# A change to a kernel

A Trainium2 kernel in raw Bass. Each change is traced through the code before it is run; then its result is given, and at the end why.

## The kernel

This version passes the check below. Parts that the changes do not touch are left out, as marked.

~~~python
import concourse.bass as bass
from concourse import mybir
from contextlib import ExitStack
def gnn_program(nc, x, src, dst, edge_attr, edge_time, We1, be1, We2, be2, Wt, bt, Wn1, bn1, Wn2, bn2,
                Wr0, br0, Wo0, Wr1, br1, Wo1, out):
    f32, bf16, i32 = mybir.dt.float32, mybir.dt.bfloat16, mybir.dt.int32
    ALU, ACT, AX = mybir.AluOpType, mybir.ActivationFunctionType, mybir.AxisListType
    P = 128
    N, F = x.shape
    E, CH = edge_attr.shape
    NT = -(-N // P)
    NP = NT * P
    WN = P
    NWIN = NP // WN
    TPG = 4
    GE = TPG * P
    NG = -(-E // GE)
    LAST = E - GE
    REPEATED = NG * GE - E
    U = 4
    assert NG % U == 0 and F == P
    HALVES = 2
    CT = 7
    NCH = NT // CT
    CN = CT * P
    BR = 4
    NODE_ROUND = NG // U - 2 - (NCH - 2) * BR
    LAG = 5
    VT = 4
    assert NCH * CT == NT and NCH == 7 and NODE_ROUND > NCH + 2
    TAIL = N - (NT - 1) * P
    EPS = 1e-5
    NOWHERE = float(1 << 20)
    NPH = 3
    table = [nc.dram_tensor(f"table{i}", (NP, F), f32, kind="Internal").ap() for i in range(NPH)]
    ctx = ExitStack()
    with ctx:
        def sb(name, shape, dt=f32):
            return ctx.enter_context(nc.sbuf_tensor(name, shape, dt))
        def bank(name):
            return ctx.enter_context(nc.psum_tensor(name, [P, 512], f32))
        def sem(name):
            return ctx.enter_context(nc.semaphore(name))
        we1, we2 = sb("we1", [CH, P]), sb("we2", [P, P])
        wn1, wn2 = sb("wn1", [P, 2, P]), sb("wn2", [P, P])
        wr = [sb("wr0", [P, P]), sb("wr1", [P, P])]
        wo = [sb("wo0", [P, P]), sb("wo1", [P, P])]
        cols = sb("cols", [P, 4])
        be1_c, be2_c, wt_c, bt_c = (cols[:, i:i + 1] for i in range(4))
        bias_rows = sb("bias_rows", [P, NPH, P])
        bn2_row = sb("bn2_row", [1, P])
        ident = sb("ident", [P, P])
        iota = sb("iota", [P, WN])
        win_base = sb("win_base", [P, NWIN])
        ones = sb("ones", [P, P])
        ones16 = sb("ones16", [P, P], bf16)
        acc_a, acc_b, degree = sb("acc_a", [P, NP]), sb("acc_b", [P, NP]), sb("degree", [P, NP])
        acc = [acc_a, acc_b, acc_a]
        x_rows = acc_b[:, :].rearrange("p (t f) -> p t f", f=F)
        own = sb("own", [P, NT, F])
        GC = HALVES * P * TPG
        dst_abs, dst_rel, src_idx = sb("dst_abs", [P, GC]), sb("dst_rel", [P, GC]), sb("src_idx", [P, GC], i32)
        base_row = sb("base_row", [1, HALVES * P], i32)
        flag = sb("flag", [1, 1], i32)
        prep = own[:, 0:4 * HALVES * TPG, :].rearrange("p t f -> p (t f)").rearrange("p (a h e) -> p a h e", a=4, h=HALVES)
        dst_i, src_i = prep[:, 0].bitcast(i32), prep[:, 1].bitcast(i32)
        dst_g, src_g = prep[:, 2], prep[:, 3]
        lo, hi, base, over = (sb(n, [P, HALVES]) for n in ("lo", "hi", "base", "over"))
        over1, over_f = sb("over1", [P, 1]), sb("over_f", [1, 1])
        past_due = sb("past_due", [P, HALVES, NCH - 1])
        due, late = sb("due", [P, HALVES]), sb("late", [P, HALVES])
        diag = sb("diag", [P, HALVES, P])
        ea = sb("ea", [P, U, TPG, CH])
        tsb = sb("tsb", [P, U, GE])
        eaT, h1, tw, efT = sb("eaT", [CH, 2, GE]), sb("h1", [P, 2, GE]), sb("tw", [P, 2, GE]), sb("efT", [P, 2, GE])
        idx = sb("idx", [P, U, TPG], i32)
        rows = sb("rows", [P, U, TPG, F])
        msg = sb("msg", [P, 2, TPG, F])
        onehot = sb("onehot", [P, 2, TPG, WN])
        rel_w = sb("rel_w", [P, TPG])
        xs, fm = sb("xs", [P, 2, CT, F]), sb("fm", [P, 2, CN])
        nm, done_rows = sb("nm", [P, 2, CT, F]), sb("done_rows", [P, 2, CT, F])
        stats, mv = sb("stats", [P, 2, CT, 6]), sb("mv", [P, 2, CT, 2])
        std, rstd, shift = (sb(n, [P, 2, CT]) for n in ("std", "rstd", "shift"))
        eps_c = sb("eps_c", [P, 1])
        B = [bank(f"bank{i}") for i in range(8)]
        ps_t, ps_h, ps_e, ps_z, ps_s, ps_d = B[:6]
        def pair(i):
            return [B[2 * i], B[2 * i + 1]]
        SPAN = [(0, 4), (4, CT)]
        def width(t):
            return (SPAN[t][1] - SPAN[t][0]) * P
        def in_fm(t):
            return slice(SPAN[t][0] * P, SPAN[t][1] * P)
        def as_rows(bank_ap, t):
            return bank_ap[:, 0:width(t)].rearrange("p (t f) -> p t f", f=F)
        s = {n: sem(n) for n in (
            "weights", "src_in", "dst_in", "src_cast", "src_turned", "src_ready", "dst_turned", "bounds", "edge_pads", "first_weights", "consts", "ident_zero", "zeroed", "prep", "prep_pe", "masked", "lists_ready",
            "idx_ready", "t_done", "a_done", "m1_done", "h_done", "m2_done", "sig_done", "b_done", "m3_done",
            "c_done", "r_done", "oh_done", "seg_done", "acc_done", "gen_rel", "gen_oh", "gen_seg", "gen_acc",
            "link", "passed_SP", "passed_Pool", "passed_PE", "passed_DVE", "acc_a_clear", "own_part", "inverse")}
# ... lines 102 to 110 left out
        def wait(eng, semaphore, value):
            if not isinstance(value, int) or value > 0:
                eng.wait_ge(semaphore, value)
        def wait_alone(eng, semaphore, value):
            wait(eng, semaphore, value)
            if not isinstance(value, int):
                eng.sem_inc(s["passed_" + str(eng.engine).split(".")[-1]], 1)
        def over_chunks(eng, step):
            for c in range(2):
                step(c, c, 0)
            with eng.Fori(1, NCH // 2) as i:
                for u in range(2):
                    step(2 * i + u, u, i)
            step(NCH - 1, (NCH - 1) % 2, (NCH - 1) // 2)
        def over_chunks_unrolled(eng, step):
            for c in range(NCH):
                step(c, c % 2, c // 2)
        def is_chunk(c):
            return not isinstance(c, int) or c < NCH
        def over_steps(eng, step, lags):
            for k in range(2 * U):
                step(k, k % U, k)
            with eng.Fori(2, NG // U) as i:
                for u in range(U):
                    step(i * U + u, u, i)
            for k in range(NG, NG + lags):
                step(k, k % U, k)
        def has(k, lag):
            return not isinstance(k, int) or 0 <= k - lag < NG
        def rows_written(eng, n, c):
            eng.wait_ge(node[n]["rows"], c + 1)
            if n != 1:
                eng.wait_ge(node[n]["rows_v"], c + 1)
        def table_stored(eng, m):
            eng.wait_ge(tables, m + 1)
        def node_blocks(eng, step, first, hook, done):
            def block(c, start, rounds):
                for h in range(2 * U):
                    step((start + h // U) * U + h % U, h % U, start + h // U)
                    hook(c, h)
                if rounds > 2:
                    with eng.Fori(2, rounds) as r:
                        for u in range(U):
                            step((start + r) * U + u, u, start + r)
                done(c)
# ... lines 156 to 159 left out
        def over_steps_and_chunks(eng, step, hook, done, lags):
            for k in range(2 * U):
                step(k, k % U, k)
            with eng.Fori(2, NODE_ROUND) as i:
                for u in range(U):
                    step(i * U + u, u, i)
            node_blocks(eng, step, NODE_ROUND, hook, done)
            for k in range(NG, NG + lags):
                step(k, k % U, k)
        def until_stored(eng, n):
            return lambda c: eng.wait_ge(stored[n + 1][0], 16 * (c + 1))
        block = ctx.enter_context(nc.Block())
        @block.sync
        def _(sp):
            cursor = [0]
            def one(dst_ap, src_ap, semaphore):
                sp.dma_start(dst_ap, src_ap).then_inc(semaphore, 16)
            def load_rows(semaphore, frm, c, u):
                if isinstance(c, int) and c == NCH - 1 and frm.shape[0] < NP:
                    sp.dma_start(xs[:, u, 0:CT - 1, :],
                                 frm[c * CN:c * CN + (CT - 1) * P, :].rearrange("(t p) f -> p t f", p=P)).then_inc(semaphore, 16)
                    sp.dma_start(xs[0:TAIL, u, CT - 1, :], frm[N - TAIL:N, :]).then_inc(semaphore, 16)
                else:
                    sp.dma_start(xs[:, u, :, :],
                                 frm[bass.ds(c * CN, CN), :].rearrange("(t p) f -> p t f", p=P)).then_inc(semaphore, 32)
            def store_rows(m, to, c, u):
                if isinstance(c, int) and c == NCH - 1 and to.shape[0] < NP:
                    sp.dma_start(to[c * CN:c * CN + (CT - 1) * P, :].rearrange("(t p) f -> p t f", p=P),
                                 done_rows[:, u, 0:CT - 1, :]).then_inc(stored[m][u], 16)
                    sp.dma_start(to[N - TAIL:N, :], done_rows[0:TAIL, u, CT - 1, :]).then_inc(stored[m][u], 16)
                else:
                    sp.dma_start(to[bass.ds(c * CN, CN), :].rearrange("(t p) f -> p t f", p=P),
                                 done_rows[:, u, :, :]).then_inc(stored[m][u], 16)
            def load_x(c):
                tiles = CT - (c == NCH - 1)
                sp.dma_start(x_rows[:, c * CT:c * CT + tiles, :],
                             x[c * CN:c * CN + tiles * P, :].rearrange("(t p) f -> p t f", p=P)).then_inc(x_in[c], 16)
            load_x(0)
            one(wn1[:, :, :], Wn1.rearrange("(a k) n -> k a n", a=2), s["first_weights"])
            one(bias_rows[:, 0, :], bn1.rearrange("(a n) -> a n", a=1).to_broadcast((P, P)), s["first_weights"])
            load_x(1)
            sp.wait_ge(s["edge_pads"], 3)
            full = (NG - 1 - P) // 64 * 64
            for to, frm, got in ((src_i, src, "src_in"), (dst_i, dst, "dst_in")):
                one(to[:, 0, :], frm[0:P * GE].rearrange("(q e) -> q e", e=GE), s[got])
                one(to[0:full, 1, :], frm[P * GE:(P + full) * GE].rearrange("(q e) -> q e", e=GE), s[got])
                one(to[full:NG - 1 - P, 1, :], frm[(P + full) * GE:(NG - 1) * GE].rearrange("(q e) -> q e", e=GE), s[got])
                one(to[NG - 1 - P:NG - P, 1, :], frm[LAST:E].rearrange("(q e) -> q e", e=GE), s[got])
                load_x(2 if to is src_i else 3)
            for c in range(4, NCH):
                load_x(c)
            sp.dma_start(x_rows[0:TAIL, NT - 1, :], x[N - TAIL:N, :]).then_inc(x_in[NCH - 1], 16)
            for w, d in ((we1, We1), (we2, We2), (wn2, Wn2), (wr[0], Wr0), (wr[1], Wr1), (wo[0], Wo0), (wo[1], Wo1)):
                one(w[:, :], d, s["weights"])
            for m, v in ((1, br0), (2, br1)):
                one(bias_rows[:, m, :], v.rearrange("(a n) -> a n", a=1).to_broadcast((P, P)), s["weights"])
            one(bn2_row[:, :], bn2.rearrange("(a n) -> a n", a=1), s["weights"])
            for i, v in enumerate((be1, be2, None, bt)):
                one(cols[:, i:i + 1], Wt.rearrange("a n -> n a") if v is None else v.rearrange("(n a) -> n a", a=1), s["weights"])
            def nodes0(c, u, i):
                wait(sp, proj[0]["rows"], c + 1)
                store_rows(0, table[0], c, u)
            over_chunks(sp, nodes0)
            def edges(g, u, i):
                wait(sp, s["t_done"], g - U + 1)
                first = LAST if isinstance(g, int) and g == NG - 1 else g * GE
                sp.dma_start(ea[:, u, :, :], edge_attr[bass.ds(first, GE), :].rearrange("(p j) c -> p j c", j=TPG)).then_inc(ea_in[u], 16)
                wait_alone(sp, s["sig_done"], g - U + 1)
                sp.dma_start(tsb[:, u, :], edge_time[bass.ds(first, GE)].rearrange("(a e) -> a e", a=1).to_broadcast((P, GE))).then_inc(ts_in[u], 16)
            for g in range(U):
                edges(g, g, g)
# ... lines 231 to 233 left out
            def own_loads(m):
                def load_own(c, m=m):
                    wait(sp, proj[m]["rows"], c)
                    load_rows(proj[m]["in0"], table[m], c, 0)
                    if m == 2:
                        load_rows(proj[m]["in1"], table[1], c, 1)
                load_own(0)
                with sp.Fori(1, NCH) as c:
                    load_own(c)
            def store(n, c, u):
                rows_written(sp, n, c)
                store_rows(n + 1, table[n + 1] if n < 2 else out, c, u)
# ... lines 246 to 258 left out
            def sorted_order():
                at = NODE_ROUND + 2
                def rounds(eng_range, start):
                    with sp.Fori(*eng_range) as r:
                        for u in range(U):
                            edges((start + r) * U + u, u, start + r)
# ... lines 265 to 278 left out
                    store(n, NCH - 1, 1)
                    sp.wait_ge(stored[n + 1][0], 16 * (NCH - 1))
                    sp.wait_ge(stored[n + 1][1], 16 * (1 + (n == 2)))
                    sp.sem_inc(tables, 1)
            sp.wait_ge(s["lists_ready"], 1)
            spread = sp.value_load(flag[0:1, 0:1], min_val=0, max_val=1)
            with sp.If(spread == 0):
                sorted_order()
            with sp.Else():
                any_order()
        @block.gpsimd
        def _(pool):
            nc.gpsimd.memset(dst_i[:, 1, :], N).then_inc(s["edge_pads"], 1)
            nc.gpsimd.memset(src_i[:, 1, :], 0).then_inc(s["edge_pads"], 1)
            nc.gpsimd.memset(x_rows[:, NT - 1, :], 0.0).then_inc(s["edge_pads"], 1)
            nc.gpsimd.memset(ident[:, :], 0.0).then_inc(s["ident_zero"], 1)
            pool.wait_ge(s["ident_zero"], 1)
            nc.gpsimd.affine_select(out=ident[:, :], in_=ident[:, :], compare_op=ALU.not_equal, fill=1.0, base=0,
                                    pattern=[[-1, P]], channel_multiplier=1).then_inc(s["consts"], 1)
            nc.gpsimd.memset(ones[:, :], 1.0).then_inc(s["consts"], 1)
            nc.gpsimd.memset(ones16[:, :], 1.0).then_inc(s["consts"], 1)
            nc.gpsimd.iota(iota[:, :], pattern=[[1, WN]], base=0, channel_multiplier=0,
                           allow_small_or_imprecise_dtypes=True).then_inc(s["consts"], 1)
            nc.gpsimd.iota(win_base[:, :], pattern=[[WN, NWIN]], base=0, channel_multiplier=0,
                           allow_small_or_imprecise_dtypes=True).then_inc(s["consts"], 1)
            nc.gpsimd.iota(past_due[:, :, :], pattern=[[P, HALVES], [-BR * U, NCH - 1]], base=1 + LAG - NODE_ROUND * U, channel_multiplier=1,
                           allow_small_or_imprecise_dtypes=True).then_inc(s["consts"], 1)
            nc.gpsimd.memset(eps_c[:, :], EPS).then_inc(s["consts"], 1)
            for a in (acc_a, degree):
                nc.gpsimd.memset(a[:, :], 0.0).then_inc(s["zeroed"], 1)
            pool.wait_ge(s["prep"], 1)
            q = NG - 1 - P
            nc.gpsimd.affine_select(out=dst_g[:, 1, :], in_=dst_g[:, 1, :], compare_op=ALU.is_ge, fill=NOWHERE,
                                    base=GE * 2 * q - REPEATED, pattern=[[1, GE]], channel_multiplier=-GE * 2).then_inc(s["masked"], 1)
            for ph in range(NPH):
                table_stored(pool, ph)
                def group(g, u, i, ph=ph):
                    pool.wait_ge(s["idx_ready"], ph * NG + g + 1)
                    if ph == 0:
                        wait_alone(pool, s["c_done"], g - U + 1)
                    elif not isinstance(g, int) or g >= U:
                        wait_alone(pool, s["seg_done"], ph * NG + g - U + 1)
                    for j in range(TPG):
                        nc.gpsimd.indirect_dma_start(
                            rows[:, u, j, :], None, table[ph][:, :],
                            bass.IndirectOffsetOnAxis(ap=idx[:, u, j:j + 1], axis=0)).then_inc(gathered[u], 16)
# ... lines 325 to 330 left out
        def _(act):
            def stage_idx(ph, g, u, i):
                if not (isinstance(g, int) and g < U):
                    before = ph * (NG // U) + (g // U if isinstance(g, int) else i)
                    act.wait_ge(gathered[u], 16 * TPG * before)
                nc.scalar.copy(idx[:, u, :], src_idx[:, bass.ds(g * TPG, TPG)]).then_inc(s["idx_ready"], 1)
            def turn(m, c, u):
                act.wait_ge(proj[m]["turned"], c + 1)
                wait(act, proj[m]["product"], c - 1 if m == 0 else c)
                for t in range(2):
                    last = nc.scalar.copy(fm[:, u, in_fm(t)], pair(0)[t][:, 0:width(t)])
                last.then_inc(proj[m]["fm"], 1)
            act.wait_ge(s["src_in"], 64)
            nc.scalar.copy(src_g[:, :, :], src_i[:, :, :]).then_inc(s["src_cast"], 1)
            over_chunks(act, lambda c, u, i: turn(0, c, u))
            act.wait_ge(s["weights"], 16 * 14)
            act.wait_ge(s["src_ready"], 1)
            act.wait_ge(s["lists_ready"], 1)
            def step(k, u, i):
                if has(k, 0):
                    stage_idx(0, k, u, i)
                if has(k, 1):
                    g = k - 1
                    act.wait_ge(s["m1_done"], g + 1)
                    wait(act, s["m2_done"], g - 1)
                    nc.scalar.activation(h1[:, (u - 1) % 2, :], ps_h[:, :], ACT.Relu, bias=be1_c).then_inc(s["h_done"], 1)
                if has(k, 2):
                    g = k - 2
                    v = (u - 2) % U
                    use = g // U + 1 if isinstance(g, int) else (i + 1 if u >= 2 else i)
                    act.wait_ge(ts_in[v], 16 * use)
                    wait(act, s["b_done"], g - 1)
                    nc.scalar.activation(tw[:, v % 2, :].rearrange("f (j p) -> f j p", j=TPG),
                                         tsb[:, v, :].rearrange("f (p j) -> f j p", j=TPG),
                                         ACT.Sigmoid, scale=wt_c, bias=bt_c).then_inc(s["sig_done"], 1)
                if has(k, 3):
                    g = k - 3
                    act.wait_ge(s["c_done"], g + 1)
                    m = msg[:, (u - 3) % 2, :, :]
                    nc.scalar.activation(m, m, ACT.Relu).then_inc(s["r_done"], 1)
            def deviations(n, c, v):
                act.wait_ge(node[n]["mv"], c + 1)
                nc.scalar.activation(std[:, v, :], mv[:, v, :, 1], ACT.Sqrt, bias=eps_c[:, :]).then_inc(node[n]["std"], 1)
            def norm(n, c, u, i, next_too=True):
                act.wait_ge(node[n]["shift"], c + 1)
                wait(act, stored[n + 1][u], 16 * i)
                for j in range(VT, CT):
                    last = nc.scalar.activation(done_rows[:, u, j, :], nm[:, u, j, :], ACT.Identity,
                                                scale=rstd[:, u, j:j + 1], bias=shift[:, u, j:j + 1])
                last.then_inc(node[n]["rows"], 1)
                if next_too and is_chunk(c + 1):
                    deviations(n, c + 1, (u + 1) % 2)
            def relu(c, u, i):
                act.wait_ge(node[1]["added"], c + 1)
                wait(act, stored[2][u], 16 * i)
                nc.scalar.activation(done_rows[:, u, :, :], nm[:, u, :, :], ACT.Relu).then_inc(node[1]["rows"], 1)
            def hook_of(n):
                def hook(c, h):
                    if n == 0 and h == 0:
                        act.wait_ge(s["acc_done"], (c * BR + NODE_ROUND) * U - LAG)
                        nc.scalar.copy(fm[:, 0, :], acc_a[:, bass.ds(c * CN, CN)])
                        nc.scalar.copy(fm[0:1, 1, :], degree[0:1, bass.ds(c * CN, CN)]).then_inc(node[0]["lhs"], 1)
                    if n == 1 and h == 3:
                        relu(c, 0, 0)
                    if n != 1 and h == 4:
                        deviations(n, c, 0)
                    if n != 1 and h == 5:
                        norm(n, c, 0, 0, False)
                return hook
            def all_phases(general):
# ... lines 401 to 409 left out
                for ph in (1, 2):
# ... lines 411 to 415 left out
                    def round_(i, ph=ph):
                        for u in range(U):
                            stage_idx(ph, (i + 1) * U + u, u, i + 1)
                        turn(ph, i - 1, 0)
                    round_(1)
                    with act.Fori(2, NCH + 1) as i:
                        round_(i)
                    ahead = NG // U if general else NODE_ROUND + 1
                    with act.Fori(NCH + 2, ahead) as i:
                        for u in range(U):
                            stage_idx(ph, i * U + u, u, i)
                    if not general:
                        def stage(k, u, i, ph=ph):
                            if has(k, 0):
                                stage_idx(ph, k, u, i)
# ... lines 431 to 446 left out
            with act.Else():
                all_phases(True)
        @block.tensor
        def _(pe):
            def transposes(dst_banks, src_of):
                for t in range(2):
                    for j in range(*SPAN[t]):
                        o = (j - SPAN[t][0]) * P
                        last = nc.tensor.transpose(dst_banks[t][:, o:o + P], src_of(j), ident[:, :])
                return last
            pe.wait_ge(s["consts"], 7)
            pe.wait_ge(s["first_weights"], 32)
            def turn(m, c, rows_ap):
                wait(pe, proj[m]["fm"], c)
                transposes(pair(0), rows_ap).then_inc(proj[m]["turned"], 1)
            def product(m, c, u, w):
                pe.wait_ge(proj[m]["fm"], c + 1)
                wait(pe, proj[m]["rows"], c)
                for t in range(2):
                    for j in range(*SPAN[t]):
                        o = (j - SPAN[t][0]) * P
                        last = nc.tensor.matmul(pair(1)[t][:, o:o + P], fm[:, u, j * P:(j + 1) * P], w, start=True, stop=True)
                last.then_inc(proj[m]["product"], 1)
            def turn_lists(lists, banks, signal):
                for h in range(HALVES):
                    for j in range(TPG):
                        v = lists[:, h, :].rearrange("q (p j) -> q j p", j=TPG)[:, j, :]
                        last = nc.tensor.transpose(banks[h][:, j * P:(j + 1) * P], v, ident[:, :])
                last.then_inc(signal, 1)
            def turn_x(c):
                pe.wait_ge(x_in[c], 32 if c == NCH - 1 else 16)
                turn(0, c, lambda j: x_rows[:, c * CT + j, :])
            turn_x(0)
            for c in range(NCH):
                if c + 1 < NCH:
                    turn_x(c + 1)
                product(0, c, c % 2, wn1[:, 0, :])
                if c == 2:
                    pe.wait_ge(s["src_cast"], 1)
                    turn_lists(src_g, [B[4], B[5]], s["src_turned"])
            pe.wait_ge(s["masked"], 1)
            turn_lists(dst_g, [B[6], B[7]], s["dst_turned"])
            pe.wait_ge(s["prep"], 2)
            nc.tensor.transpose(B[0][0:1, 0:P], over1[:, :], ident[:, :])
            for h in range(HALVES):
                nc.tensor.transpose(B[0][0:1, (h + 1) * P:(h + 2) * P], base[:, h:h + 1], ident[:, :])
            for h in range(HALVES):
                last = nc.tensor.matmul(B[1][:, h * P:(h + 1) * P], ones[:, :], diag[:, h, :], start=True, stop=True)
            last.then_inc(s["bounds"], 1)
            pe.wait_ge(s["weights"], 16 * 14)
            pe.wait_ge(s["lists_ready"], 1)
            def segment_sum(ph, k, lag, u, i, general):
                g = k - lag
                v = (u - lag) % U
                seq = ph * NG + g
                if ph == 0:
                    wait_alone(pe, s["r_done"], g + 1)
                    data = msg[:, v % 2, :, :]
                else:
                    use = ph * (NG // U) + (g // U + 1 if isinstance(g, int) else (i + 1))
                    wait_alone(pe, gathered[v], 16 * TPG * use)
                    data = rows[:, v, :, :]
                def window(oh, signal):
                    if ph == 0:
                        for j in range(TPG):
                            half = oh[:, j, :].bitcast(bf16).rearrange("p (n t) -> p t n", t=2)[:, 1, :]
                            nc.tensor.matmul(ps_d[:, 0:WN], ones16[:, :], half, start=(j == 0), stop=(j == TPG - 1))
                    for j in range(TPG):
                        last = nc.tensor.matmul(ps_s[:, 0:WN], data[:, j, :], oh[:, j, :], start=(j == 0), stop=(j == TPG - 1))
                    last.then_inc(signal, 1)
                if general:
                    oh = onehot[:, 0, :, :]
                    with pe.Fori(0, NWIN - 1) as w:
                        pe.wait_ge(s["gen_oh"], seq * NWIN + w + 1)
                        window(oh, s["gen_seg"])
                    pe.wait_ge(s["gen_oh"], seq * NWIN + NWIN)
                    window(oh, s["seg_done"])
                else:
                    pe.wait_ge(s["oh_done"], seq + 1)
                    wait(pe, s["acc_done"], seq)
                    window(onehot[:, v % 2, :, :], s["seg_done"])
            def step_of(general):
                def step(k, u, i):
                    if has(k, 0):
                        use = k // U + 1 if isinstance(k, int) else i + 1
                        pe.wait_ge(ea_in[u], 16 * use)
                        wait_alone(pe, s["a_done"], k)
                        for j in range(TPG):
                            last = nc.tensor.transpose(ps_t[0:CH, j * P:(j + 1) * P], ea[:, u, j, :], ident[:, :])
                        last.then_inc(s["t_done"], 1)
                    if has(k, 1):
                        g = k - 1
                        pe.wait_ge(s["a_done"], g + 1)
                        wait(pe, s["h_done"], g)
                        nc.tensor.matmul(ps_h[:, :], we1[:, :], eaT[:, (u - 1) % 2, :], start=True, stop=True).then_inc(s["m1_done"], 1)
                    if has(k, 2):
                        g = k - 2
                        pe.wait_ge(s["h_done"], g + 1)
                        wait(pe, s["b_done"], g)
                        nc.tensor.matmul(ps_e[:, :], we2[:, :], h1[:, (u - 2) % 2, :], start=True, stop=True).then_inc(s["m2_done"], 1)
                    if has(k, 3):
                        g = k - 3
                        pe.wait_ge(s["b_done"], g + 1)
                        wait(pe, s["c_done"], g)
                        for j in range(TPG):
                            last = nc.tensor.matmul(ps_z[:, j * P:(j + 1) * P], efT[:, (u - 3) % 2, j * P:(j + 1) * P],
                                                    wn1[:, 1, :], start=True, stop=True)
                        last.then_inc(s["m3_done"], 1)
                    if has(k, 4):
                        segment_sum(0, k, 4, u, i, general)
                return step
            def node_products(n):
                def chunk(c, u, i):
                    pe.wait_ge(node[n]["lhs"], c + 1)
                    wait(pe, node[n]["added"], c - 1)
                    for t in range(2):
                        for j in range(*SPAN[t]):
                            o = (j - SPAN[t][0]) * P
                            last = nc.tensor.matmul(pair(u)[t][:, o:o + P], fm[:, u, j * P:(j + 1) * P], wr[n - 1][:, :],
                                                    start=True, stop=True)
                    last.then_inc(node[n]["product"], 1)
                return chunk
            def message_products(c, u, i):
                wait(pe, node[0]["added"], c - 1)
                for t in range(2):
                    for j in range(*SPAN[t]):
                        at = pair(u)[t][:, (j - SPAN[t][0]) * P:(j - SPAN[t][0] + 1) * P]
                        nodes_of = slice(c * CN + j * P, c * CN + (j + 1) * P)
                        nc.tensor.matmul(at, acc_a[:, nodes_of], wn2[:, :], start=True, stop=False)
                        last = nc.tensor.matmul(at, degree[0:1, nodes_of], bn2_row[:, :], start=False, stop=True)
                last.then_inc(node[0]["product"], 1)
            def chunk_products(n, c, u):
                if n > 0 or u == 0:
                    pe.wait_ge(node[n]["lhs"], c + 1)
                for t in range(2):
                    for j in range(*SPAN[t]):
                        at = pair(3)[t][:, (j - SPAN[t][0]) * P:(j - SPAN[t][0] + 1) * P]
                        if n > 0:
                            last = nc.tensor.matmul(at, fm[:, u, j * P:(j + 1) * P], wr[n - 1][:, :], start=True, stop=True)
                            continue
                        if u == 0:
                            sums, degrees = fm[:, 0, j * P:(j + 1) * P], fm[0:1, 1, j * P:(j + 1) * P]
                        else:
                            nodes_of = slice(c * CN + j * P, c * CN + (j + 1) * P)
                            sums, degrees = acc_a[:, nodes_of], degree[0:1, nodes_of]
                        nc.tensor.matmul(at, sums, wn2[:, :], start=True, stop=False)
                        last = nc.tensor.matmul(at, degrees, bn2_row[:, :], start=False, stop=True)
                last.then_inc(node[n]["product"], 1)
            def hook_of(n):
                def hook(c, h):
                    if h == 1:
                        chunk_products(n, c, 0)
                return hook
            def all_phases(general):
                if general:
                    over_steps(pe, step_of(True), 5)
                    pe.wait_ge(s["acc_done"], NG)
                    over_chunks_unrolled(pe, message_products)
# ... lines 605 to 608 left out
                for ph in (1, 2):
                    def step(k, u, i, ph=ph):
                        segment_sum(ph, k, 0, u, i, general)
# ... lines 612 to 614 left out
                    def round_(i, ph=ph, step=step):
                        for u in range(U):
                            step(i * U + u, u, i)
                        pe.wait_ge(proj[ph]["in0"], 32 * i)
                        turn(ph, i - 1, lambda j: xs[:, 0, j, :])
                        product(ph, i - 1, 0, wo[ph - 1][:, :])
                    round_(1)
                    with pe.Fori(2, NCH + 1) as i:
                        round_(i)
                    with pe.Fori(NCH + 1, NG // U if general else NODE_ROUND) as i:
                        for u in range(U):
                            step(i * U + u, u, i)
# ... lines 627 to 629 left out
                    else:
                        node_blocks(pe, step, NODE_ROUND, hook_of(ph), lambda c: None)
                        chunk_products(ph, NCH - 1, 1)
            spread = pe.value_load(flag[0:1, 0:1], min_val=0, max_val=1)
            with pe.If(spread == 0):
                all_phases(False)
            with pe.Else():
                all_phases(True)
        @block.vector
        def _(dve):
            steps = [0]
            def link(ins):
                steps[0] += 1
                ins.then_inc(s["link"], 1)
                dve.wait_ge(s["link"], steps[0])
            def project(m, c, u, before):
# ... lines 646 to 648 left out
                for t in range(2):
                    a, b = SPAN[t]
                    to = done_rows[:, u, a:b, :] if m == 0 else own[:, bass.ds(c * CT + a, b - a), :] if m == 1 else nm[:, 0, a:b, :]
                    last = nc.vector.tensor_tensor(to, as_rows(pair(1)[t], t),
                                                   bias_rows[:, m:m + 1, :].to_broadcast((P, b - a, F)), ALU.add)
                if m == 2:
                    last.then_inc(s["own_part"], 1)
                    dve.wait_ge(s["own_part"], c + 1)
                    dve.wait_ge(proj[2]["in1"], 32 * (c + 1))
                    last = nc.vector.tensor_tensor(own[:, bass.ds(c * CT, CT), :], nm[:, 0, :, :], xs[:, 1, :, :], ALU.add)
                last.then_inc(proj[m]["rows"], 1)
            dve.wait_ge(s["dst_in"], 16 * 4)
# ... lines 661 to 674 left out
            for h in range(HALVES):
                last = nc.vector.tensor_scalar(diag[:, h, :], ident[:, :], base[:, h:h + 1], None, ALU.mult)
            last.then_inc(s["prep"], 1)
            dve.wait_ge(s["first_weights"], 32)
            for c in range(NCH):
                project(0, c, c % 2, c // 2)
                if c == 2:
                    dve.wait_ge(s["src_turned"], 1)
                    for h in range(HALVES):
                        to = src_idx[:, h * P * TPG:(h + 1) * P * TPG].rearrange("p (q j) -> p q j", j=TPG)
                        last = nc.vector.tensor_copy(to, B[4 + h][:, :].rearrange("p (j q) -> p q j", j=TPG))
                    last.then_inc(s["src_ready"], 1)
            dve.wait_ge(s["dst_turned"], 1)
            for h in range(HALVES):
                to = dst_abs[:, h * P * TPG:(h + 1) * P * TPG].rearrange("p (q j) -> p q j", j=TPG)
                last = nc.vector.tensor_copy(to, B[6 + h][:, :].rearrange("p (j q) -> p q j", j=TPG))
            link(last)
            dve.wait_ge(s["bounds"], 1)
            link(nc.vector.tensor_reduce(over_f[:, :], B[0][0:1, 0:P], AX.X, ALU.max))
            nc.vector.tensor_scalar(flag[:, :], over_f[:, :], float(WN), None, ALU.is_ge)
            nc.vector.tensor_copy(base_row[:, :], B[0][0:1, P:(1 + HALVES) * P])
            for h in range(HALVES):
                to, frm = (a[:, h * P * TPG:(h + 1) * P * TPG].rearrange("p (q j) -> p q j", j=TPG) for a in (dst_rel, dst_abs))
                for j in range(TPG):
                    last = nc.vector.tensor_tensor(to[:, :, j], frm[:, :, j], B[1][:, h * P:(h + 1) * P], ALU.subtract)
            last.then_inc(s["lists_ready"], 1)
            dve.wait_ge(s["lists_ready"], 1)
            dve.wait_ge(s["weights"], 16 * 14)
            dve.wait_ge(s["zeroed"], 2)
            def one_hots(seq, cols_ap, v, signal):
                for j in range(TPG):
                    last = nc.vector.tensor_scalar(onehot[:, v, j, :], iota[:, :], cols_ap(j), None, ALU.is_equal)
                last.then_inc(signal, 1)
            def fast_one_hots(ph, g, v):
                wait(dve, s["seg_done"], ph * NG + g - 1)
                one_hots(None, lambda j: dst_rel[:, bass.ds(g * TPG + j, 1)], v % 2, s["oh_done"])
            def fast_add(ph, g, at):
                seq = ph * NG + g
                dve.wait_ge(s["seg_done"], seq + 1)
                wait(dve, s["acc_done"], seq)
                if ph == 0:
                    o = degree[:, bass.ds(at, WN)]
                    nc.vector.tensor_tensor(o, o, ps_d[:, 0:WN], ALU.add)
                o = acc[ph][:, bass.ds(at, WN)]
                nc.vector.tensor_tensor(o, o, ps_s[:, 0:WN], ALU.add).then_inc(s["acc_done"], 1)
            def base_of(g):
                return dve.value_load(base_row[0:1, bass.ds(g, 1)], min_val=0, max_val=NP - WN)
            def all_windows(ph, g):
                seq = ph * NG + g
                def window(w, at, signal, value):
                    nc.vector.tensor_scalar(rel_w[:, :], dst_abs[:, bass.ds(g * TPG, TPG)], win_base[:, bass.ds(w, 1)], None,
                                            ALU.subtract).then_inc(s["gen_rel"], 1)
                    dve.wait_ge(s["gen_rel"], seq * NWIN + w + 1)
                    one_hots(None, lambda j: rel_w[:, j:j + 1], 0, s["gen_oh"])
                    dve.wait_ge(signal, value)
                    if ph == 0:
                        o = degree[:, bass.ds(at, WN)]
                        nc.vector.tensor_tensor(o, o, ps_d[:, 0:WN], ALU.add)
                    o = acc[ph][:, bass.ds(at, WN)]
                    nc.vector.tensor_tensor(o, o, ps_s[:, 0:WN], ALU.add).then_inc(s["gen_acc"], 1)
                    dve.wait_ge(s["gen_acc"], seq * NWIN + w + 1)
                with dve.Fori(0, NWIN - 1) as w:
                    window(w, w * WN, s["gen_seg"], seq * (NWIN - 1) + w + 1)
                window(NWIN - 1, (NWIN - 1) * WN, s["seg_done"], seq + 1)
                dve.sem_inc(s["acc_done"], 1)
            def step_of(general):
                def step(k, u, i):
                    if has(k, 0):
                        dve.wait_ge(s["t_done"], k + 1)
                        wait(dve, s["m1_done"], k - 1)
                        nc.vector.tensor_copy(eaT[:, u % 2, :], ps_t[0:CH, :]).then_inc(s["a_done"], 1)
                    if not general and has(k, 5):
                        fast_add(0, k - 5, base_of(k - 5))
                    if not general and has(k, 3):
                        fast_one_hots(0, k - 3, u - 3)
                    if has(k, 2):
                        g = k - 2
                        dve.wait_ge(s["m2_done"], g + 1)
                        dve.wait_ge(s["sig_done"], g + 1)
                        wait(dve, s["m3_done"], g - 1)
                        nc.vector.scalar_tensor_tensor(out=efT[:, u % 2, :], in0=ps_e[:, :], scalar=be2_c, in1=tw[:, u % 2, :],
                                                       op0=ALU.add, op1=ALU.mult).then_inc(s["b_done"], 1)
                    if has(k, 3):
                        g = k - 3
                        v = (u - 3) % U
                        use = g // U + 1 if isinstance(g, int) else (i + 1 if u == 3 else i)
                        dve.wait_ge(s["m3_done"], g + 1)
                        dve.wait_ge(gathered[v], 16 * TPG * use)
                        wait(dve, s["seg_done"], g - 1)
                        nc.vector.tensor_tensor(msg[:, v % 2, :, :], ps_z[:, :].rearrange("p (j f) -> p j f", j=TPG),
                                                rows[:, v, :, :], ALU.add).then_inc(s["c_done"], 1)
                    if general and has(k, 4):
                        all_windows(0, k - 4)
                return step
            def norm_scale(n, c, u, busy=True):
                dve.wait_ge(node[n]["std"], c + 1)
                nc.vector.reciprocal(rstd[:, u, :], std[:, u, :]).then_inc(node[n]["rstd"], 1)
                dve.wait_ge(node[n]["rstd"], c + 1)
                nc.vector.scalar_tensor_tensor(out=shift[:, u, :], in0=mv[:, u, :, 0], scalar=-1.0, in1=rstd[:, u, :],
                                               op0=ALU.mult, op1=ALU.mult).then_inc(node[n]["shift"], 1)
                if busy:
                    wait(dve, stored[n + 1][u], 16 * (c // 2))
                for j in range(VT):
                    last = nc.vector.tensor_scalar(done_rows[:, u, j, :], nm[:, u, j, :], mv[:, u, j, 0:1], rstd[:, u, j:j + 1],
                                                   ALU.subtract, ALU.mult)
                last.then_inc(node[n]["rows_v"], 1)
            def row_stats(n, c, v):
                wait_alone(dve, node[n]["added"], c + 1)
                for j in range(CT):
                    last = nc.vector.bn_stats(stats[:, v, j, :], nm[:, v, j, :])
                last.then_inc(node[n]["stats"], 1)
            def moments(n, c, v):
                wait_alone(dve, node[n]["stats"], c + 1)
                for j in range(CT):
                    last = nc.vector.bn_aggr(mv[:, v, j, :], stats[:, v, j, :])
                last.then_inc(node[n]["mv"], 1)
            def messages_and_x(c, v, banks):
                dve.wait_ge(node[0]["product"], c + 1)
                for t in range(2):
                    a, b = SPAN[t]
                    last = nc.vector.scalar_tensor_tensor(out=nm[:, v, a:b, :], in0=x_rows[:, bass.ds(c * CT + a, b - a), :], scalar=2.0,
                                                          in1=as_rows(banks[t], t), op0=ALU.mult, op1=ALU.add)
                last.then_inc(node[0]["added"], 1)
            def means(n, c, u):
                nc.vector.tensor_tensor(fm[:, u, :], acc[n][:, bass.ds(c * CN, CN)], degree[:, bass.ds(c * CN, CN)],
                                        ALU.mult).then_inc(node[n]["lhs"], 1)
            def add_own(n, c, v, banks):
                dve.wait_ge(node[n]["product"], c + 1)
                for t in range(2):
                    a, b = SPAN[t]
                    last = nc.vector.tensor_tensor(nm[:, v, a:b, :], as_rows(banks[t], t),
                                                   own[:, bass.ds(c * CT + a, b - a), :], ALU.add)
                last.then_inc(node[n]["added"], 1)
            def inverse_degree(c):
                at = degree[:, bass.ds(c * CN, CN)]
                nc.vector.tensor_scalar(at, at, 1.0, None, ALU.max).then_inc(s["inverse"], 1)
                wait_alone(dve, s["inverse"], 2 * c + 1)
                nc.vector.reciprocal(at, at).then_inc(s["inverse"], 1)
            def nodes_any_order(n):
                def sums(c):
                    v = c % 2 if isinstance(c, int) else None
                    messages_and_x(c, v, pair(v))
                    row_stats(0, c, v)
                    moments(0, c, v)
                def free_means(c, u):
                    wait(dve, node[n]["product"], c - 1)
                    means(n, c, u)
                def free_add(c, v):
                    if n == 1:
                        wait(dve, node[1]["rows"], c - 1)
                    add_own(n, c, v, pair(v))
                    if n == 2:
                        row_stats(2, c, v)
                        moments(2, c, v)
                def nodes0(c, u, i):
                    norm_scale(0, c, u)
                    if is_chunk(c + 1):
                        sums(c + 1)
                def nodes1(c, u, i):
                    if is_chunk(c + 1):
                        free_means(c + 1, (u + 1) % 2)
                    free_add(c, u)
                def nodes2(c, u, i):
                    if is_chunk(c + 2):
                        free_means(c + 2, u)
                    norm_scale(2, c, u)
                    if is_chunk(c + 1):
                        free_add(c + 1, (u + 1) % 2)
# ... lines 843 to 853 left out
            def hook_of(n):
                def hook(c, h):
                    if n > 0 and h == 0:
                        dve.wait_ge(s["acc_done"], (c * BR + NODE_ROUND) * U - LAG + n * NG)
                        means(n, c, 0)
                    if h == 2:
                        (add_own(n, c, 0, pair(3)) if n > 0 else messages_and_x(c, 0, pair(3)))
                    if n != 1 and h == 3:
                        row_stats(n, c, 0)
                    if n != 1 and h == 4:
                        moments(n, c, 0)
                    if n != 1 and h == 5:
                        norm_scale(n, c, 0, False)
                return hook
            def last_chunk(n):
                c = NCH - 1
                if n == 0:
                    messages_and_x(c, 1, pair(3))
                else:
                    means(n, c, 1)
                    add_own(n, c, 1, pair(3))
                if n != 1:
                    row_stats(n, c, 1)
                    moments(n, c, 1)
                    norm_scale(n, c, 1, False)
            def all_phases(general):
                table_stored(dve, 0)
                if general:
                    over_steps(dve, step_of(True), 6)
                    dve.wait_ge(s["acc_done"], NG)
                    nodes_any_order(0)
# ... lines 885 to 889 left out
                for ph in (1, 2):
                    def step(g, u, i, ph=ph):
                        if general:
                            all_windows(ph, g)
                            return
                        fast_one_hots(ph, g, u)
                        if not (isinstance(g, int) and g == 0):
                            fast_add(ph, g - 1, base_of(g - 1))
                    def groups(i, step=step):
                        for u in range(U):
                            step(i * U + u, u, i)
# ... lines 901 to 925 left out
_INS = ['x', 'src', 'dst', 'edge_attr_64', 'edge_weight', 'L0_gnn_We1', 'L0_gnn_be1', 'L0_gnn_We2', 'L0_gnn_be2',
        'L0_gnn_Wt', 'L0_gnn_bt', 'L0_gnn_Wn1', 'L0_gnn_bn1', 'L0_gnn_Wn2', 'L0_gnn_bn2', 'L1_gnn_W_rel0',
        'L1_gnn_b_rel0', 'L1_gnn_W_root0', 'L1_gnn_W_rel1', 'L1_gnn_b_rel1', 'L1_gnn_W_root1']
_OUT = ((6250, 128), 'float32')
def kernel(**inputs):
# ... lines 931 to 936 left out
    for name in _INS:
        a = _np.ascontiguousarray(inputs[name])
        arrays[f"in_{name}"] = a
        args.append(nc.dram_tensor(f"in_{name}", a.shape, _mybir.dt.from_np(a.dtype), kind="ExternalInput").ap())
    shape, dtype = _OUT
    args.append(nc.dram_tensor("out_0", shape, _mybir.dt.from_np(_np.dtype(dtype)), kind="ExternalOutput").ap())
# ... lines 943 to 946 left out
~~~

## The check

Each version is built for the chip and then run in the instruction-level simulator with its race detector on. The run must end, and the outputs must be finite and agree with the reference within bounds. A version can fail by a data race, a semaphore race, a deadlock, NaN or inf, wrong values, a read of memory that it has not written, or a refusal by the build. The simulator fills memory that was never written with NaN and refuses most reads of bytes that still belong to an earlier tile.

## Change 1, to the kernel above

~~~diff
--- before.py
+++ after.py
@@ -27,7 +27,7 @@
     NODE_ROUND = NG // U - 2 - (NCH - 2) * BR
     LAG = 5
     VT = 4
-    assert NCH * CT == NT and NCH == 7 and NODE_ROUND > NCH + 2
+    assert 2 * CH == P and NCH * CT == NT and NCH == 7 and NODE_ROUND > NCH + 2
     TAIL = N - (NT - 1) * P
     EPS = 1e-5
     NOWHERE = float(1 << 20)
@@ -41,7 +41,7 @@
             return ctx.enter_context(nc.psum_tensor(name, [P, 512], f32))
         def sem(name):
             return ctx.enter_context(nc.semaphore(name))
-        we1, we2 = sb("we1", [CH, P]), sb("we2", [P, P])
+        we1, we2 = sb("we1", [P, 2, P]), sb("we2", [P, P])
         wn1, wn2 = sb("wn1", [P, 2, P]), sb("wn2", [P, P])
         wr = [sb("wr0", [P, P]), sb("wr1", [P, P])]
         wo = [sb("wo0", [P, P]), sb("wo1", [P, P])]
@@ -72,7 +72,7 @@
         diag = sb("diag", [P, HALVES, P])
         ea = sb("ea", [P, U, TPG, CH])
         tsb = sb("tsb", [P, U, GE])
-        eaT, h1, tw, efT = sb("eaT", [CH, 2, GE]), sb("h1", [P, 2, GE]), sb("tw", [P, 2, GE]), sb("efT", [P, 2, GE])
+        eaT, h1, tw, efT = sb("eaT", [2 * CH, 2, GE // 2]), sb("h1", [P, 2, GE]), sb("tw", [P, 2, GE]), sb("efT", [P, 2, GE])
         idx = sb("idx", [P, U, TPG], i32)
         rows = sb("rows", [P, U, TPG, F])
         msg = sb("msg", [P, 2, TPG, F])
@@ -198,7 +198,7 @@
             one(wn1[:, :, :], Wn1.rearrange("(a k) n -> k a n", a=2), s["first_weights"])
             one(bias_rows[:, 0, :], bn1.rearrange("(a n) -> a n", a=1).to_broadcast((P, P)), s["first_weights"])
             load_x(1)
-            sp.wait_ge(s["edge_pads"], 3)
+            sp.wait_ge(s["edge_pads"], 4)
             full = (NG - 1 - P) // 64 * 64
             for to, frm, got in ((src_i, src, "src_in"), (dst_i, dst, "dst_in")):
                 one(to[:, 0, :], frm[0:P * GE].rearrange("(q e) -> q e", e=GE), s[got])
@@ -209,7 +209,7 @@
             for c in range(4, NCH):
                 load_x(c)
             sp.dma_start(x_rows[0:TAIL, NT - 1, :], x[N - TAIL:N, :]).then_inc(x_in[NCH - 1], 16)
-            for w, d in ((we1, We1), (we2, We2), (wn2, Wn2), (wr[0], Wr0), (wr[1], Wr1), (wo[0], Wo0), (wo[1], Wo1)):
+            for w, d in ((we1[0:CH, 0, :], We1), (we1[CH:2 * CH, 1, :], We1), (we2, We2), (wn2, Wn2), (wr[0], Wr0), (wr[1], Wr1), (wo[0], Wo0), (wo[1], Wo1)):
                 one(w[:, :], d, s["weights"])
             for m, v in ((1, br0), (2, br1)):
                 one(bias_rows[:, m, :], v.rearrange("(a n) -> a n", a=1).to_broadcast((P, P)), s["weights"])
@@ -291,6 +291,7 @@
             nc.gpsimd.memset(dst_i[:, 1, :], N).then_inc(s["edge_pads"], 1)
             nc.gpsimd.memset(src_i[:, 1, :], 0).then_inc(s["edge_pads"], 1)
             nc.gpsimd.memset(x_rows[:, NT - 1, :], 0.0).then_inc(s["edge_pads"], 1)
+            nc.gpsimd.memset(we1[:, :, :], 0.0).then_inc(s["edge_pads"], 1)
             nc.gpsimd.memset(ident[:, :], 0.0).then_inc(s["ident_zero"], 1)
             pool.wait_ge(s["ident_zero"], 1)
             nc.gpsimd.affine_select(out=ident[:, :], in_=ident[:, :], compare_op=ALU.not_equal, fill=1.0, base=0,
@@ -343,7 +344,7 @@
             act.wait_ge(s["src_in"], 64)
             nc.scalar.copy(src_g[:, :, :], src_i[:, :, :]).then_inc(s["src_cast"], 1)
             over_chunks(act, lambda c, u, i: turn(0, c, u))
-            act.wait_ge(s["weights"], 16 * 14)
+            act.wait_ge(s["weights"], 16 * 15)
             act.wait_ge(s["src_ready"], 1)
             act.wait_ge(s["lists_ready"], 1)
             def step(k, u, i):
@@ -493,7 +494,7 @@
             for h in range(HALVES):
                 last = nc.tensor.matmul(B[1][:, h * P:(h + 1) * P], ones[:, :], diag[:, h, :], start=True, stop=True)
             last.then_inc(s["bounds"], 1)
-            pe.wait_ge(s["weights"], 16 * 14)
+            pe.wait_ge(s["weights"], 16 * 15)
             pe.wait_ge(s["lists_ready"], 1)
             def segment_sum(ph, k, lag, u, i, general):
                 g = k - lag
@@ -531,14 +532,19 @@
                         use = k // U + 1 if isinstance(k, int) else i + 1
                         pe.wait_ge(ea_in[u], 16 * use)
                         wait_alone(pe, s["a_done"], k)
-                        for j in range(TPG):
-                            last = nc.tensor.transpose(ps_t[0:CH, j * P:(j + 1) * P], ea[:, u, j, :], ident[:, :])
+                        for q in range(TPG // 2):
+                            pair_of = ea[:, u, 2 * q:2 * q + 2, :].rearrange("p j c -> p (j c)")
+                            last = nc.tensor.transpose(ps_t[:, q * P:(q + 1) * P], pair_of, ident[:, :])
                         last.then_inc(s["t_done"], 1)
                     if has(k, 1):
                         g = k - 1
                         pe.wait_ge(s["a_done"], g + 1)
                         wait(pe, s["h_done"], g)
-                        nc.tensor.matmul(ps_h[:, :], we1[:, :], eaT[:, (u - 1) % 2, :], start=True, stop=True).then_inc(s["m1_done"], 1)
+                        for odd in range(2):
+                            to = ps_h[:, :].rearrange("f (q o p) -> f q o p", o=2, p=P)
+                            last = nc.tensor.matmul(to[:, :, odd, :], we1[:, odd, :],
+                                                    eaT[:, (u - 1) % 2, :].rearrange("c (q p) -> c q p", p=P), start=True, stop=True)
+                        last.then_inc(s["m1_done"], 1)
                     if has(k, 2):
                         g = k - 2
                         pe.wait_ge(s["h_done"], g + 1)
@@ -699,7 +705,7 @@
                     last = nc.vector.tensor_tensor(to[:, :, j], frm[:, :, j], B[1][:, h * P:(h + 1) * P], ALU.subtract)
             last.then_inc(s["lists_ready"], 1)
             dve.wait_ge(s["lists_ready"], 1)
-            dve.wait_ge(s["weights"], 16 * 14)
+            dve.wait_ge(s["weights"], 16 * 15)
             dve.wait_ge(s["zeroed"], 2)
             def one_hots(seq, cols_ap, v, signal):
                 for j in range(TPG):
@@ -742,7 +748,7 @@
                     if has(k, 0):
                         dve.wait_ge(s["t_done"], k + 1)
                         wait(dve, s["m1_done"], k - 1)
-                        nc.vector.tensor_copy(eaT[:, u % 2, :], ps_t[0:CH, :]).then_inc(s["a_done"], 1)
+                        nc.vector.tensor_copy(eaT[:, u % 2, :], ps_t[:, 0:GE // 2]).then_inc(s["a_done"], 1)
                     if not general and has(k, 5):
                         fast_add(0, k - 5, base_of(k - 5))
                     if not general and has(k, 3):
~~~

### Trace

1. Hunks in the diff's order.
- The assert gains `2 * CH == P`.
- `we1` goes from `[CH, P]` to `[P, 2, P]`.
- `eaT` goes from `[CH, 2, GE]` to `[2 * CH, 2, GE // 2]`.
- SP waits for `edge_pads` 4 instead of 3.
- The weight list loads `We1` twice, into `we1[0:CH, 0, :]` and `we1[CH:2 * CH, 1, :]`.
- Pool adds a memset of `we1` that increments `edge_pads`.
- The `weights` waits on ACT, PE and DVE go from 16*14 to 16*15.
- PE turns two tiles per transpose into `ps_t` (bank 0), twice per group.
- PE makes `ps_h` (bank 1) with two matmuls instead of one.
- DVE copies `ps_t[:, 0:GE // 2]` into `eaT`.

2. Assert and sizes. P = 128, TPG = 4, GE = 512. The input is named `edge_attr_64`, which points to CH = 64, so 2*64 = 128 holds. The shape itself is not printed, so this rests on the name. Per partition, `we1` grows from 512 to 1024 bytes and `eaT` shrinks from 2*512*4 = 4096 to 2*256*4 = 2048 bytes. The net is 1536 bytes less, so space is no concern.

3. Does the zero fill of `we1` race with the two loads? Pool issues four memsets that each increment `edge_pads`: `dst_i`, `src_i`, `x_rows`, `we1`. The total is 4, and SP's `sp.wait_ge(s["edge_pads"], 4)` can only be met when all four have completed. SP issues the weight loads well after that wait, so the write-after-write is ordered. The wait also still covers the three pads that the index loads and `x_in` need. No other increment of this semaphore is printed.

4. The `weights` count. The list has 8 entries now: `we1` twice, `we2`, `wn2`, two `wr`, two `wo`. Two bias rows, one `bn2_row` and four columns follow: 8 + 2 + 1 + 4 = 15 transfers, 240 in all. Each of the three printed waits asks for 16*15 = 240, the full total, so no partial completion can satisfy it. The DMA page of the Trainium skill says that only the full increments show that all data landed, and the full total is what is asked for. `one(w[:, :], d, ...)` slices an AP of shape [64, 128] with two indices, and `We1` is [64, 128]; both match.

5. Who writes every byte of `we1` before PE reads it? The memset writes all [128, 2, 128] words. The loads overwrite rows 0..63 of slot 0 and rows 64..127 of slot 1. The other halves stay 0.0. PE reads after `weights` 240, which follows SP's wait on Pool, so the zeros are ordered through that chain as well. The memset is a GpSimd write to SBUF, which is legal.

6. The transposes. For q = 0 the operand is `ea[:, u, 0:2, :]`, with steps 64 and 1 over counts 2 and 64, which merge into a dense [128, 128]. The output `ps_t[:, 0:128]` has row o*64 + c and column p, holding ea[p, o, c]. For q = 1 the output is columns 128..255 with tiles 2 and 3. Operand, identity and output are all 128 x 128 fp32. Both lie in bank 0. Does the second transpose spoil the first? The PSUM page of the Trainium skill says that a start flag clears bits over the bank and leaves data; nothing accumulates here, so columns 0..127 stay.

7. Partitions 64..127 of bank 0 are newly used in the edge phase. Earlier users are the ACT reads in `turn` and the DVE reads of `B[0][0:1, ...]`. ACT's last read increments `fm`, which `product` waits for on PE. The DVE reads precede the increment of `lists_ready`, which PE awaits before step 0: `pe.wait_ge(s["lists_ready"], 1)`. For that, PE's earlier writes were also followed by `bounds`. Hence the first transpose meets no open reader.

8. `ps_t` reuse. Trip k = 0: no wait needed. k = 1: `a_done` >= 1, so the copy of group 0 has ended. A middle trip with k = 10 needs `a_done` >= 10, which means copies 0..9. The last, NG-1, needs NG-1. The copy reads columns 0..255 after `t_done` k+1, which only the second transpose increments; the page on TensorE says matmuls complete in program order, and a transpose is one. Source and destination are both [128, 256].

9. `eaT` reuse. DVE at k writes slot k % 2 after `m1_done` >= k-1. For k = 2 that is 1, so group 0 has been multiplied. The increment moved to the `odd = 1` matmul, the later one, so it covers both readers of the slot by the same order. For k = 3 it is 2, meaning group 1, slot 1. No stale use appears.

10. Does `ps_h` receive the same column order? `"f (q o p) -> f q o p"` with o = 2, p = 128 gives q = 2; `to[:, :, odd, :]` is columns q*256 + odd*128 + p, that is (2q + odd)*128 + p. The moving operand column q*128 + p holds tile 2q in rows 0..63 and tile 2q+1 in rows 64..127. With `we1[:, 0, :]`, rows 64..127 are zero, leaving We1.T times tile 2q. With `we1[:, 1, :]`, it is tile 2q+1. So column j*128 + p is tile j, as the old code produced and as `tw` with its `f j p` view expects. Zero times finite data adds 0, so values keep.

11. Legality of these matmuls. Stationary is 128 x 128, moving is [128, 2, 128] = 256 columns, and output is [128, 2, 128] with step 256 inside one 2 KiB bank. Partition is dim 0 in each. The PSUM page speaks of a strided output as setting bits only on the columns it addresses, so it is an allowed form. The second `start=True` clears the first's bits, but neither group adds anything later, and 2*2*128 = 512 columns are all written before ACT reads.

12. `ps_h` reuse: `wait(pe, s["h_done"], g)` stands before both matmuls; ACT waits `m1_done` g+1, raised by the second. Bank 1 is therefore never read during a write. SP's reload of `ea` waits `t_done`, raised after both transposes have read it. The general path uses the same `step_of`, so the same counts serve it.

13. Omitted parts of `sorted_order`, `any_order` and `all_phases` could name `weights` or `eaT`, but no printed line suggests a conflict. The riskiest new access is the PE read of the zero halves of `we1`, closed by `sp.wait_ge(s["edge_pads"], 4)` ahead of the loads and the 16*15 wait. A small doubt stays on the three-dimensional strided matmul output. The forecast is that this version passes.

Verdict before the run: it passes the check (chance of passing: 92 in 100).

### Result

The version passed the check.

## Why change 1 passed

A near version failed with a data race:

~~~text
PsumBankConflict: PSUM bank conflict (core 0): PE WRITE(bank1) and the earlier PE WRITE(bank1) both use PSUM bank 1, partitions 0-31, and nothing orders them: the earlier instruction is PE instruction #124 and engine PE is only synchronized with PE instructions through #121. PSUM collision: two Tensor Engine matmuls from different row tiles (stationary operands at SBUF partitions 0 and 64, tiling mode 64x128) write the same PSUM bank quadrant (partitions 0-127 and 0-127) without ordering. The PE array runs different row tiles of one tiling mode concurrently; on trn2 this is NRT error 1004 (PSUM_COLLISION) at 4 or more fp32 columns per matmul and silently wrong sums at 1-2 columns.
[cut]
~~~

From that version to this one:

~~~diff
--- before.py
+++ after.py
@@ -42,5 +42,5 @@
         def sem(name):
             return ctx.enter_context(nc.semaphore(name))
-        we1, we2 = sb("we1", [2 * CH, P]), sb("we2", [P, P])
+        we1, we2 = sb("we1", [P, 2, P]), sb("we2", [P, P])
         wn1, wn2 = sb("wn1", [P, 2, P]), sb("wn2", [P, P])
         wr = [sb("wr0", [P, P]), sb("wr1", [P, P])]
@@ -199,5 +199,5 @@
             one(bias_rows[:, 0, :], bn1.rearrange("(a n) -> a n", a=1).to_broadcast((P, P)), s["first_weights"])
             load_x(1)
-            sp.wait_ge(s["edge_pads"], 3)
+            sp.wait_ge(s["edge_pads"], 4)
             full = (NG - 1 - P) // 64 * 64
             for to, frm, got in ((src_i, src, "src_in"), (dst_i, dst, "dst_in")):
@@ -210,5 +210,5 @@
                 load_x(c)
             sp.dma_start(x_rows[0:TAIL, NT - 1, :], x[N - TAIL:N, :]).then_inc(x_in[NCH - 1], 16)
-            for w, d in ((we1[0:CH, :], We1), (we1[CH:2 * CH, :], We1), (we2, We2), (wn2, Wn2), (wr[0], Wr0), (wr[1], Wr1), (wo[0], Wo0), (wo[1], Wo1)):
+            for w, d in ((we1[0:CH, 0, :], We1), (we1[CH:2 * CH, 1, :], We1), (we2, We2), (wn2, Wn2), (wr[0], Wr0), (wr[1], Wr1), (wo[0], Wo0), (wo[1], Wo1)):
                 one(w[:, :], d, s["weights"])
             for m, v in ((1, br0), (2, br1)):
@@ -292,4 +292,5 @@
             nc.gpsimd.memset(src_i[:, 1, :], 0).then_inc(s["edge_pads"], 1)
             nc.gpsimd.memset(x_rows[:, NT - 1, :], 0.0).then_inc(s["edge_pads"], 1)
+            nc.gpsimd.memset(we1[:, :, :], 0.0).then_inc(s["edge_pads"], 1)
             nc.gpsimd.memset(ident[:, :], 0.0).then_inc(s["ident_zero"], 1)
             pool.wait_ge(s["ident_zero"], 1)
@@ -541,7 +542,7 @@
                         wait(pe, s["h_done"], g)
                         for odd in range(2):
-                            on, to = slice(odd * CH, (odd + 1) * CH), ps_h[:, :].rearrange("f (q o p) -> f q o p", o=2, p=P)
-                            last = nc.tensor.matmul(to[:, :, odd, :], we1[on, :],
-                                                    eaT[on, (u - 1) % 2, :].rearrange("c (q p) -> c q p", p=P), start=True, stop=True)
+                            to = ps_h[:, :].rearrange("f (q o p) -> f q o p", o=2, p=P)
+                            last = nc.tensor.matmul(to[:, :, odd, :], we1[:, odd, :],
+                                                    eaT[:, (u - 1) % 2, :].rearrange("c (q p) -> c q p", p=P), start=True, stop=True)
                         last.then_inc(s["m1_done"], 1)
                     if has(k, 2):
~~~

The easiest place to break is the pair of first-layer matmuls. Both write `ps_h`, which is bank 1, with no semaphore between them. What keeps them safe is `we1[:, odd, :]` against `eaT[:, (u - 1) % 2, :]`: both operands start at partition 0 and span all 128 rows, so the two matmuls do not sit in different row tiles. The other tile's rows are cancelled by zeros from `nc.gpsimd.memset(we1[:, :, :], 0.0)`, and `sp.wait_ge(s["edge_pads"], 4)` places that fill before the two `We1` loads.

The near version used `we1[on, :]` and `eaT[on, (u - 1) % 2, :]`, with `on` covering 64 rows at 0 or at 64. Its message reports stationary operands at SBUF partitions 0 and 64, mode 64x128, both writing bank 1. The pair is likely those `odd = 0` and `odd = 1` matmuls; instruction #124 is not tied to a source line. Disjoint columns did not help.

The deciding rule is in the message and on the Trainium skill's PSUM page: different row tiles may not access one PSUM bank at the same time, and software must order them. Issue order on PE does not.

On a chip. No chip run of this version is shown, and a pass in the simulator leaves that open.

The trace in hindsight. Steps 10 and 11 decided it: the zero halves give the right sums, and step 11 has the stationary operand at 128 x 128. The trace nevertheless never asked whether two unordered PE writes to bank 1 could come from different row tiles. Step 11 discussed operand shapes, the strided output, start flags and column coverage, but not row tiles, and step 13 named the zero halves as the riskiest access, though it did name the `edge_pads` wait that closes them. Step 2 took CH = 64 from the name `edge_attr_64`; the passing run settles it through `2 * CH == P`. The doubt about the strided output is settled for the simulator only. Step 13 rested partly on left-out lines.

To carry over. When one matmul is split into several that write the same PSUM bank quadrant, check the start partition and row count of each stationary operand: slices at partitions 0 and 64 in one tiling mode are different row tiles that run concurrently and need ordering, even for disjoint columns.
